# A change to a kernel

A Trainium2 kernel in Tile for eight cores. Each change is traced through the code before it is run; then its result is given, and at the end why.

## The inputs

From the reference program:

~~~python
kernel_name = 'mk_seq_postln_d1_jaxref_r2_29f903'
_drawn_inputs = setup_float32
def setup_float32(seed: int=0):
    np.random.seed(seed)
    _w = jnp.asarray
    def _L0_attn_setup():
        import jax, jax.numpy as jnp
        import numpy as np
        B, S, D = (8, 2048, 512)
        H, DK, DV, L = (8, 64, 64, 128)
        key = jax.random.key(0)
        ks = jax.random.split(key, 6)
        x = jax.random.normal(ks[0], (B, S, D), dtype=jnp.float32)
        sd = 1.0 / np.sqrt(D)
        Wq = jax.random.normal(ks[1], (D, H * DK), dtype=jnp.float32) * sd
        Wk = jax.random.normal(ks[2], (D, H * DK), dtype=jnp.float32) * sd
        Wv = jax.random.normal(ks[3], (D, H * DV), dtype=jnp.float32) * sd
        betas = jax.random.normal(ks[4], (1, H, 1, DV), dtype=jnp.float32)
        Wo = jax.random.normal(ks[5], (H * DV, D), dtype=jnp.float32) * (1.0 / np.sqrt(H * DV))
        return {'x': x, 'Wq': Wq, 'Wk': Wk, 'Wv': Wv, 'betas': betas, 'Wo': Wo}
    _L0_attn_in = _L0_attn_setup()
    def _L0_ffn_setup():
        import jax, jax.numpy as jnp
        import numpy as np
        EPS = 1e-05
        def _quantize(W):
            gamma = jnp.mean(jnp.abs(W))
            return jnp.clip(jnp.round(W / (gamma + EPS)), -1.0, 1.0)
        key = jax.random.key(0)
        k_x, k_w1, k_b1, k_w2, k_b2 = jax.random.split(key, 5)
        n_embd = 512
        d_ff = 4 * n_embd
        B, S = (4, 2048)
        bound1 = 1.0 / np.sqrt(n_embd)
        bound2 = 1.0 / np.sqrt(d_ff)
        x = jax.random.normal(k_x, (B, S, n_embd), dtype=jnp.float32)
        W1 = jax.random.uniform(k_w1, (d_ff, n_embd), jnp.float32, -bound1, bound1)
        b1 = jax.random.uniform(k_b1, (d_ff,), jnp.float32, -bound1, bound1)
        W2 = jax.random.uniform(k_w2, (n_embd, d_ff), jnp.float32, -bound2, bound2)
        b2 = jax.random.uniform(k_b2, (n_embd,), jnp.float32, -bound2, bound2)
        return {'x': x, 'W1': W1, 'b1': b1, 'W2': W2, 'b2': b2}
    _L0_ffn_in = _L0_ffn_setup()
    _d = {'L0_attn_x': _L0_attn_in['x'], 'L0_attn_Wq': _L0_attn_in['Wq'], 'L0_attn_Wk': _L0_attn_in['Wk'], 'L0_attn_Wv': _L0_attn_in['Wv'], 'L0_attn_betas': _L0_attn_in['betas'], 'L0_attn_Wo': _L0_attn_in['Wo'], 'L0_ffn_W1': _L0_ffn_in['W1'], 'L0_ffn_b1': _L0_ffn_in['b1'], 'L0_ffn_W2': _L0_ffn_in['W2'], 'L0_ffn_b2': _L0_ffn_in['b2']}
    _x0 = _d['L0_attn_x']
    _d['L0_attn_x'] = jax.random.normal(jax.random.fold_in(jax.random.key(0), 1), (8, 1024, 512), dtype=_x0.dtype)
    del _x0
    return _d
def setup_float32(seed=0):
    import zlib
    import numpy as np
    out = dict(_drawn_inputs(seed))
    spreads = {}
    factors = {'L0_ffn_b1': 43.484, 'L0_ffn_b2': 64.0}
    for name, (base, spread) in spreads.items():
        noise = np.random.default_rng([zlib.crc32(name.encode()), seed]).standard_normal(out[name].shape)
        drawn = base * np.exp(spread * noise) if base else spread * noise
        out[name] = jnp.asarray(drawn.astype(out[name].dtype))
    for name, factor in factors.items():
        out[name] = (out[name] * factor).astype(out[name].dtype)
    return out
def setup_inputs():
    return {k: jnp.asarray(v).astype(jnp.bfloat16) for k, v in setup_float32(0).items()}
~~~

## The kernel

This version passes the check below.

~~~python
from concourse import bass, mybir
from concourse.masks import make_identity
from concourse.libnrt import PhysicalAddress, logical_to_physical_core_id
from concourse.replica_groups import get_dma_mask_from_physical
BF = mybir.dt.bfloat16
F32 = mybir.dt.float32
ALU = mybir.AluOpType
ACT = mybir.ActivationFunctionType
AX = mybir.AxisListType
ENG = mybir.EngineType
GROUPS = [list(range(8))]
MESH = ("core_a", "core_b", "hbm")
EPS = 1e-5
def input_shard_spec():
    return {
        "L0_attn_x": (MESH, None, None),
        "L0_ffn_W1": (MESH, None),
        "L0_ffn_W2": (None, MESH),
    }
def kernel(tc, ins, outs):
    nc = tc.nc
    x, out = ins["L0_attn_x"], outs[0]
    W1, W2 = ins["L0_ffn_W1"], ins["L0_ffn_W2"]
    b1, b2, betas = ins["L0_ffn_b1"], ins["L0_ffn_b2"], ins["L0_attn_betas"]
    NCH, D, NH = 8, 512, 8
    from contextlib import ExitStack
    with ExitStack() as es:
        const = es.enter_context(tc.sbuf_pool(name="const", bufs=1))
        work = es.enter_context(tc.sbuf_pool(name="work", bufs=2))
        stat = es.enter_context(tc.sbuf_pool(name="stat", bufs=4))
        dram = es.enter_context(tc.tile_pool(name="dram", bufs=1, space=bass.MemoryType.DRAM))
        ps = es.enter_context(tc.psum_pool(name="ps", bufs=1))
        def mm_ps():
            return ps.tile([128, 512], F32, name="mm", bufs=5)
        def tr_ps():
            t = ps.tile([128, 4, 128], BF, name="tr", bufs=2)
            return t
        nc.scalar.preload_act_table_set("natural_log_exp_and_others")
        xn = const.tile([128, NCH, D], BF, name="xn")
        xr = x.rearrange("o (c p) d -> p (o c) d", p=128)
        w1s = const.tile([128, 2, 512], BF, name="w1s")
        w2s = const.tile([128, 4, 256], BF, name="w2s")
        wq = const.tile([128, 4, 512], BF, name="wq")
        wk = const.tile([128, 4, 512], BF, name="wk")
        wv = const.tile([128, 4, 512], BF, name="wv")
        wo = const.tile([128, 4, 512], BF, name="wo")
        for i in range(2):
            nc.sync.dma_start(out=xn[:, 2 * i:2 * i + 2, :], in_=xr[:, 2 * i:2 * i + 2, :])
        for w, nm in ((wk, "Wk"), (wq, "Wq")):
            for i in range(2):
                sl = slice(i * 256, i * 256 + 256)
                nc.sync.dma_start(out=w[:, :, sl], in_=ins["L0_attn_" + nm].rearrange("(k p) n -> p k n", p=128)[:, :, sl])
        gb = const.tile([128, 8, 64], BF, name="gb")
        gpb = const.tile([128, 4, 64], BF, name="gpb")
        b1n = const.tile([16, 128], BF, name="b1n")
        b2b = const.tile([128, 512], BF, name="b2b")
        bet = betas.rearrange("o h l d -> (o l) h d")
        bet2 = betas.rearrange("o (j q) l d -> (o l) q j d", q=2)
        nc.sync.dma_start(out=wv[:], in_=ins["L0_attn_Wv"].rearrange("(k p) n -> p k n", p=128))
        nc.sync.dma_start(out=w1s[:], in_=W1.rearrange("(t p) d -> p t d", p=128))
        nc.sync.dma_start(out=w2s[:], in_=W2.rearrange("(t p) f -> p t f", p=128))
        nc.sync.dma_start(out=gb[:], in_=bet.to_broadcast([128, 8, 64]))
        nc.sync.dma_start(out=gpb[0:64], in_=bet2[:, 0].to_broadcast([64, 4, 64]))
        nc.sync.dma_start(out=gpb[64:128], in_=bet2[:, 1].to_broadcast([64, 4, 64]))
        nc.sync.dma_start(out=xn[:, 4:8, :], in_=xr[:, 4:8, :])
        nc.sync.dma_start(out=wo[:], in_=ins["L0_attn_Wo"].rearrange("(k p) n -> p k n", p=128))
        nc.sync.dma_start(out=b1n[:], in_=b1.rearrange("(t p) -> t p", p=128))
        nc.sync.dma_start(out=b2b[:], in_=b2.rearrange("(o d) -> o d", o=1).to_broadcast([128, 512]))
        wz = const.tile([128, 512], BF, name="wz")
        nc.vector.memset(wz[:], 0.0)
        ident = const.tile([128, 128], BF, name="ident")
        make_identity(nc, ident[:])
        ones = const.tile([128, 128], F32, name="ones")
        nc.vector.memset(ones[:], 1.0)
        sel = const.tile([128, 4, 128], BF, name="sel")
        for q in range(2):
            r = slice(q * 64, q * 64 + 4)
            nc.vector.tensor_copy(out=sel[r], in_=ident[r, r].unsqueeze(2).to_broadcast([4, 4, 128]))
        mneg = [const.tile([128, 68], BF, name=f"mneg{i}") for i in range(2)]
        vb = [const.tile([128, 8, 65], BF, name=f"vb{i}") for i in range(3)]
        v2b = [const.tile([128, 8, 65], BF, name=f"v2b{i}") for i in range(3)]
        for t in mneg:
            nc.gpsimd.memset(t[:], 0.0)
        for t in vb + v2b:
            nc.gpsimd.memset(t[:, :, 64:65], 1.0)
        z0l = const.tile([1, 128], BF, name="z0l")
        nc.vector.memset(z0l[:], 1.0)
        z0r = const.tile([1, 4, 65], BF, name="z0r")
        nc.vector.memset(z0r[:], 0.0)
        nc.vector.memset(z0r[:, :, 64:65], 1.0 / 64)
        epst = const.tile([128, 1], F32, name="epst")
        nc.vector.memset(epst[:], EPS)
        gd = const.tile([128, 8, 64], BF, name="gd")
        gm = const.tile([128, 4, 65], F32, name="gm")
        nc.gpsimd.memset(gm[:], 1.0)
        def sigm(dst, b, sgn, name):
            n = list(b.shape)
            e = work.tile(n, F32, name=name, bufs=1)
            nc.vector.scalar_tensor_tensor(out=e[:], in0=b, scalar=-1.0, in1=b, op0=ALU.mult, op1=ALU.min)
            nc.scalar.activation(e[:], e[:], ACT.Exp)
            nc.scalar.activation(e[:], e[:], ACT.Ln, bias=1.0)
            m = work.tile(n, F32, name="r1")
            nc.vector.tensor_scalar(out=m[:], in0=b, scalar1=-sgn, scalar2=0.0, op0=ALU.mult, op1=ALU.max)
            nc.vector.tensor_tensor(out=e[:], in0=e[:], in1=m[:], op=ALU.add)
            nc.scalar.activation(dst, e[:], ACT.Exp, scale=-1.0)
        asum = const.tile([128, 2], F32, name="asum")
        asall = const.tile([128, 8, 2], F32, name="asall")
        wraw = const.tile([128, 2, 8, 128], BF, name="wraw")
        wqt = const.tile([128, 2, 1024], BF, name="wqt")
        wall = [const.tile([128, 8, 1024], BF, name=f"wall{i}") for i in range(2)]
        w1t = wall[0][:].rearrange("p r (c f) -> p r c f", c=4)
        w2t = wall[1][:].rearrange("p r (t d) -> p (r t) d", t=2)
        b1c = const.tile([128, 16], F32, name="b1c")
        def wprep_sums():
            nc.vector.tensor_reduce(out=asum[:, 0:1], in_=w1s[:], axis=AX.XY, op=ALU.add, apply_absolute_value=True)
            nc.vector.tensor_reduce(out=asum[:, 1:2], in_=w2s[:], axis=AX.XY, op=ALU.add, apply_absolute_value=True)
            with tc.collective(replica_groups=GROUPS, shared_outs=[asall[:]], sems=1) as cc:
                inc = cc.remote_dma_broadcast_einops(asall[:], asum[:], remote_sem=cc.sems[0], repeat="R p f -> S p R f")
                cc.wait_inc(cc.sems[0], inc, acquire=[asall[:]])
        def wprep_xpose(m, g):
            tp = tr_ps()
            for j in range(4):
                k = g * 4 + j
                if m == 0:
                    dc, ft = k // 2, k % 2
                    src = w1s[:, ft, dc * 128:(dc + 1) * 128]
                else:
                    ft, dc = k // 4, k % 4
                    src = w2s[:, dc, ft * 128:(ft + 1) * 128]
                nc.tensor.transpose(tp[:, j, :], src, ident[:])
            nc.scalar.copy(out=wraw[:, m, g * 4:g * 4 + 4, :], in_=tp[:])
        def wprep_quant():
            s2 = const.tile([128, 2], F32, name="s2")
            nc.vector.tensor_reduce(out=s2[:], in_=asall[:].rearrange("p r k -> p k r"), axis=AX.X, op=ALU.add)
            gps = mm_ps()
            nc.tensor.matmul(gps[:, 0:2], lhsT=ones[:], rhs=s2[:], start=True, stop=True)
            thr = const.tile([128, 2, 2], F32, name="thr")
            nc.vector.tensor_scalar(out=thr[:, 0, :], in0=gps[:, 0:2], scalar1=0.5 / (2048 * 512), scalar2=0.5 * EPS, op0=ALU.mult, op1=ALU.add)
            nc.vector.tensor_scalar(out=thr[:, 1, :], in0=thr[:, 0, :], scalar1=-1.0, scalar2=None, op0=ALU.mult)
            for m in range(2):
                src = wraw[:, m].rearrange("p a b -> p (a b)")
                ta = work.tile([128, 1024], BF, name="ta", bufs=1)
                nc.vector.tensor_scalar(out=ta[:], in0=src, scalar1=thr[:, 0, m:m + 1], scalar2=None, op0=ALU.is_gt)
                tb = work.tile([128, 1024], BF, name="tb", bufs=1)
                nc.vector.tensor_scalar(out=tb[:], in0=src, scalar1=thr[:, 1, m:m + 1], scalar2=None, op0=ALU.is_lt)
                nc.vector.tensor_tensor(out=wqt[:, m, :], in0=ta[:], in1=tb[:], op=ALU.subtract)
                with tc.collective(replica_groups=GROUPS, shared_outs=[wall[m][:]], sems=1) as cc:
                    inc = cc.remote_dma_broadcast_einops(wall[m][:], wqt[:, m, :], remote_sem=cc.sems[0], repeat="R p f -> S p R f")
                    cc.wait_inc(cc.sems[0], inc, acquire=[wall[m][:]])
            b1p = tr_ps()
            nc.tensor.transpose(b1p[:, 0, 0:16], b1n[:], ident[0:16, 0:16])
            nc.vector.tensor_copy(out=b1c[:], in_=b1p[:, 0, 0:16])
        xT = const.tile([128, 4, 1024], BF, name="xT")
        qT = [const.tile([128, 4, 512], BF, name=f"qT{i}") for i in range(2)]
        kT = [const.tile([128, 4, 512], BF, name=f"kT{i}") for i in range(2)]
        y = const.tile([128, NCH, 512], BF, name="y")
        yT = const.tile([128, 4, 1024], BF, name="yT")
        memp = ps.tile([128, 4, 65], F32, name="memp")
        def layernorm(pre, dst, on_act):
            st = stat.tile([128, 6], F32, name="bst")
            nc.vector.bn_stats(out=st[:], in_=pre)
            mv = stat.tile([128, 2], F32, name="bmv")
            nc.vector.bn_aggr(out=mv[:], in_=st[:])
            rs = stat.tile([128, 1], F32, name="brs")
            nc.scalar.activation(rs[:], mv[:, 1:2], ACT.Ln, bias=epst[:])
            nc.scalar.activation(rs[:], rs[:], ACT.Exp, scale=-0.5)
            if on_act:
                nm = stat.tile([128, 1], F32, name="bnm")
                nc.vector.tensor_scalar(out=nm[:], in0=mv[:, 0:1], scalar1=rs[:, 0:1], scalar2=-1.0, op0=ALU.mult, op1=ALU.mult)
                nc.scalar.activation(dst, pre, ACT.Identity, bias=nm[:], scale=rs[:])
            else:
                nc.vector.tensor_scalar(out=dst, in0=pre, scalar1=mv[:, 0:1], scalar2=rs[:, 0:1], op0=ALU.subtract, op1=ALU.mult)
        sqs, sks = [None] * 2, [None] * 2
        def xpose(c):
            tp = tr_ps()
            for k in range(4):
                nc.tensor.transpose(tp[:, k, :], xn[:, c, k * 128:(k + 1) * 128], ident[:])
            nc.scalar.copy(out=xT[:, :, c * 128:(c + 1) * 128], in_=tp[:])
        def project(half, which, pr):
            hs = slice(half * 512, half * 512 + 512)
            w, dst, sdst = (wk, kT[half], sks[half]) if which else (wq, qT[half], sqs[half])
            p = mm_ps()
            for k in range(4):
                nc.tensor.matmul(p[:], lhsT=w[:, k, pr * 128:(pr + 1) * 128], rhs=xT[:, k, hs], start=k == 0, stop=k == 3)
            nc.scalar.copy(out=dst[:, pr, :], in_=p[:])
            e = work.tile([128, 512], BF, name="elu")
            nc.vector.tensor_scalar(out=e[:], in0=dst[:, pr, :], scalar1=0.0, scalar2=None, op0=ALU.min)
            nc.scalar.activation(e[:], e[:], ACT.Exp)
            nc.vector.scalar_tensor_tensor(out=sdst[:, pr, :], in0=dst[:, pr, :], scalar=1.0, in1=e[:], op0=ALU.add, op1=ALU.max)
        mem_prev = [None]
        class Chunk:
            pass
        def at_scores(k):
            c, half, cs = k.c, k.c // 4, k.cs
            k.mn = mneg[c % 2]
            S = [mm_ps() for q in range(2)]
            for pr in range(4):
                for q in range(2):
                    r = slice(q * 64, q * 64 + 64)
                    nc.tensor.matmul(S[q][:, pr * 128:pr * 128 + 128], lhsT=qT[half][r, pr, cs], rhs=kT[half][r, pr, cs], start=True, stop=True)
            for q in range(2):
                nc.vector.tensor_reduce(out=k.mn[:, q * 64:q * 64 + 4], in_=S[q][:].rearrange("p (a b) -> p a b", a=4), axis=AX.X, op=ALU.max, negate=True)
        def at_values(k):
            c = k.c
            p = mm_ps()
            for j in range(4):
                nc.tensor.matmul(p[:], lhsT=xT[:, j, c * 128:c * 128 + 128], rhs=wv[:, j, :], start=j == 0, stop=j == 3)
            k.v, k.v2 = vb[c % 3], v2b[c % 3]
            nc.scalar.copy(out=k.v[:, :, 0:64], in_=p[:].rearrange("p (h d) -> p h d", h=8))
            nc.gpsimd.tensor_tensor(out=k.v2[:, :, 0:64], in0=k.v[:, :, 0:64], in1=gd[:], op=ALU.mult)
        def at_maxt(k):
            tp = tr_ps()
            nc.tensor.transpose(tp[0:68, 0, :], k.mn[:], ident[:])
            k.mT = work.tile([68, 128], BF, name="mT")
            nc.vector.tensor_copy(out=k.mT[:], in_=tp[0:68, 0, :])
        def at_skt(k):
            if k.c == NCH - 1:
                return
            skT = sks[k.c // 4]
            tp = tr_ps()
            for pr in range(4):
                nc.tensor.transpose(tp[:, pr, :], skT[:, pr, k.cs], ident[:])
            k.sk = work.tile([128, 512], BF, name="sk")
            nc.vector.tensor_copy(out=k.sk[:], in_=tp[:].rearrange("p a b -> p (a b)"))
        def at_probs(k):
            half, cs = k.c // 4, k.cs
            ST = [mm_ps() for q in range(2)]
            for pr in range(4):
                for q in range(2):
                    r = slice(q * 64, q * 64 + 64)
                    nc.tensor.matmul(ST[q][:, pr * 128:pr * 128 + 128], lhsT=kT[half][r, pr, cs], rhs=qT[half][r, pr, cs], start=pr == 0, stop=False, skip_group_check=True)
            for pr in range(4):
                for q in range(2):
                    r = slice(q * 64, q * 64 + 4)
                    nc.tensor.matmul(ST[q][:, pr * 128:pr * 128 + 128], lhsT=sel[r, pr, :], rhs=k.mT[r, :], start=False, stop=True, skip_group_check=True)
            k.PT = work.tile([128, 2, 512], BF, name="PT")
            for q in range(2):
                nc.scalar.activation(k.PT[:, q, :], ST[q][:], ACT.Exp, scale=0.125)
        def normed(dst, ps2, stname):
            for q in range(2):
                a3 = ps2[q][:, 0:260].rearrange("p (a b) -> p a b", b=65)
                ra = stat.tile([128, 4], F32, name=stname)
                nc.vector.reciprocal(out=ra[:], in_=a3[:, :, 64])
                nc.vector.tensor_tensor(out=dst[:, :, q, :], in0=a3[:, :, 0:64], in1=ra[:].unsqueeze(2).to_broadcast([128, 4, 64]), op=ALU.mult)
        def at_read(k):
            if k.c == 0:
                return
            mem = mem_prev[0]
            k.tA = work.tile([128, 4, 2, 64], BF, name="tA")
            A = [mm_ps() for q in range(2)]
            for pr in range(4):
                for q in range(2):
                    r = slice(q * 64, q * 64 + 64)
                    nc.tensor.matmul(A[q][:, pr * 65:pr * 65 + 65], lhsT=sqs[k.c // 4][r, pr, k.cs], rhs=mem[r, pr, :], start=True, stop=True)
            normed(k.tA, A, "ra")
        def at_write(k):
            if k.c == NCH - 1:
                return
            if k.c == 0:
                nc.tensor.matmul(memp[:].rearrange("p a b -> p (a b)"), lhsT=z0l[:], rhs=z0r[:].rearrange("p a b -> p (a b)"), start=True, stop=False, skip_group_check=True)
            for pr in range(4):
                for q in range(2):
                    h = 2 * pr + q
                    nc.tensor.matmul(memp[q * 64:q * 64 + 64, pr, :], lhsT=k.sk[:, h * 64:h * 64 + 64], rhs=k.v[:, h, :], start=False, stop=False, skip_group_check=True)
            mem = work.tile([128, 4, 65], BF, name="mem")
            nc.vector.tensor_tensor(out=mem[:], in0=memp[:], in1=gm[:], op=ALU.mult)
            mem_prev[0] = mem
        def at_local(k):
            B = [mm_ps() for q in range(2)]
            tB = work.tile([128, 4, 2, 64], BF, name="tB")
            for q in range(2):
                for pr in range(4):
                    nc.tensor.matmul(B[q][:, pr * 65:pr * 65 + 65], lhsT=k.PT[:, q, pr * 128:pr * 128 + 128], rhs=k.v2[:, 2 * pr + q, :], start=True, stop=True)
            normed(tB, B, "rb")
            k.att = tB
            if k.c > 0:
                k.att = work.tile([128, 4, 2, 64], BF, name="att")
                nc.vector.tensor_tensor(out=k.att[:], in0=k.tA[:], in1=tB[:], op=ALU.add)
        def at_attt(k):
            tp = tr_ps()
            for pr in range(4):
                nc.tensor.transpose(tp[:, pr, :], k.att[:, pr].rearrange("p q d -> p (q d)"), ident[:])
            k.aT = work.tile([128, 4, 128], BF, name="aT")
            nc.scalar.copy(out=k.aT[:], in_=tp[:])
        def at_out(k):
            p = mm_ps()
            nc.tensor.matmul(p[:], lhsT=ident[:], rhs=xn[:, k.c, :], start=True, stop=False)
            for pr in range(4):
                nc.tensor.matmul(p[:], lhsT=k.aT[:, pr, :], rhs=wo[:, pr, :], start=False, stop=pr == 3)
            layernorm(p[:], y[:, k.c, :], True)
        def at_yt(k):
            tp = tr_ps()
            for j in range(4):
                nc.tensor.transpose(tp[:, j, :], y[:, k.c, j * 128:(j + 1) * 128], ident[:])
            nc.scalar.copy(out=yT[:, :, k.c * 128:k.c * 128 + 128], in_=tp[:])
        FG = [(0, 2), (2, 6), (6, 8)]
        hts = {}
        def ffn1(g, ft):
            c0, c1 = FG[g]
            n = (c1 - c0) * 128
            if ft == 0:
                hts[g] = work.tile([128, 16, 512], BF, name="hT")
            hT = hts[g]
            p = mm_ps()
            for j in range(4):
                nc.tensor.matmul(p[:, 0:n], lhsT=w1t[:, ft // 2, j, (ft % 2) * 128:(ft % 2) * 128 + 128], rhs=yT[:, j, c0 * 128:c1 * 128], start=j == 0, stop=j == 3)
            if ft % 2 == 0:
                nc.scalar.activation(hT[:, ft, 0:n], p[:, 0:n], ACT.Relu, bias=b1c[:, ft:ft + 1])
            else:
                nc.vector.tensor_scalar(out=hT[:, ft, 0:n], in0=p[:, 0:n], scalar1=b1c[:, ft:ft + 1], scalar2=0.0, op0=ALU.add, op1=ALU.max)
        f2 = {}
        def ffn2(c, part):
            g = [i for i, (a, b) in enumerate(FG) if a <= c < b][0]
            cs = slice((c - FG[g][0]) * 128, (c - FG[g][0]) * 128 + 128)
            hT = hts[g]
            if part == 0:
                yb = work.tile([128, 512], BF, name="yb")
                nc.gpsimd.tensor_tensor(out=yb[:], in0=y[:, c, :], in1=b2b[:], op=ALU.add)
                f2[c] = mm_ps()
                f2[c, 1] = yb
            p = f2[c]
            for ft in range(part * 4, part * 4 + 4):
                nc.tensor.matmul(p[:], lhsT=hT[:, ft, cs], rhs=w2t[:, ft, :], start=ft == 0, stop=False)
            if part < 3:
                return
            nc.tensor.matmul(p[:], lhsT=ident[:], rhs=f2[c, 1][:], start=False, stop=True)
            o = work.tile([128, 512], BF, name="o", bufs=3)
            layernorm(p[:], o[:], False)
            send(c, o)
        recv = dram.tile([8, 7, 128, 512], BF, name="recv")
        outr = out.rearrange("b (c p) d -> c b p d", p=128)
        occ = [None]
        def send(c, o):
            cc = occ[0]
            for arm in tc.SwitchCoreId([ENG.Pool, ENG.SP], n=128):
                rank = arm.logical % 8
                root = logical_to_physical_core_id(arm.logical - rank, arm.node_id_4, trn_type="TRN2")
                if rank == 0:
                    nc.sync.dma_start(out=outr[c, 0], in_=o[:])
                    cc.wait_entry_barrier(synchronizes=[recv[c]])
                    total = 0
                    for s in range(1, 8):
                        sp = logical_to_physical_core_id(arm.logical + s, arm.node_id_4, trn_type="TRN2")
                        total += bin(get_dma_mask_from_physical(sp, root)).count("1")
                    cc.wait_inc(cc.sems[c], total, acquire=[recv[c]])
                    nc.sync.dma_start(out=outr[c, 1:8], in_=recv[c])
                else:
                    pa = PhysicalAddress.from_phys(root, node_id=arm.node_id_4)
                    cc.remote_dma(recv[c, rank - 1], o[:], remote_sem=cc.sems[c], pid=pa.pnc, routing_id=pa.rid,
                                  dma_engine_mask=get_dma_mask_from_physical(arm.pa.phys, root))
        for half in range(2):
            sqs[half] = work.tile([128, 4, 512], BF, name="sqT")
            sks[half] = work.tile([128, 4, 512], BF, name="skT")
        ev = []
        def at(t, fn, *a):
            ev.append((t, len(ev), fn, a))
        for c in range(NCH):
            k = Chunk()
            k.c, k.cs = c, slice((c % 4) * 128, (c % 4) * 128 + 128)
            for dt, fn in ((0, at_scores), (0.2, at_values), (2, at_maxt), (2.1, at_skt), (3, at_probs), (3.1, at_read), (3.2, at_write),
                           (5, at_local), (7, at_attt), (8.1, at_out), (10.5, at_yt)):
                at(4 * c + dt, fn, k)
        t = 0.3
        for m in range(2):
            for g in range(2):
                at(t, wprep_xpose, m, g)
                t += 0.01
        at(1.5, wprep_quant)
        for i, c in enumerate(range(4, 8)):
            at(0.5 + 0.5 * i, xpose, c)
        for i in range(8):
            at(2.5 + 1.6 * i, project, 1, 1 - i // 4, i % 4)
        f0 = [(ffn1, 0, ft) for ft in range(16)] + [(ffn2, c, p) for c in range(0, 2) for p in range(4)]
        t = 16.4
        for f in f0:
            at(t, *f)
            t += 0.5 if f[0] is ffn1 else 1.0
        f1 = [(ffn1, 1, ft) for ft in range(16)] + [(ffn2, c, p) for c in range(2, 6) for p in range(4)]
        t = 32.3
        for f in f1:
            at(t, *f)
            t += 0.5
        f1 = [(ffn1, 2, ft) for ft in range(16)] + [(ffn2, c, p) for c in range(6, 8) for p in range(4)]
        t = 60
        for f in f1:
            at(t, *f)
            t += 0.5
        ev.sort(key=lambda e: e[:2])
        with tc.manual_schedule(engines={ENG.PE, ENG.Activation, ENG.DVE}):
            warm = mm_ps()
            for i in range(12):
                nc.tensor.matmul(warm[:], lhsT=wz[:, 0:128], rhs=wz[:], start=True, stop=True)
            for c in range(4):
                xpose(c)
            for pr in range(4):
                project(0, 1, pr)
            for pr in range(4):
                project(0, 0, pr)
        with tc.manual_schedule(engines={ENG.PE}):
            sigm(gd[:], gb[:], -1.0, "ta")
            sigm(gm[:, :, 0:64], gpb[:], 1.0, "tb")
            wprep_sums()
            for e in [e for e in ev if e[0] < 16]:
                e[2](*e[3])
            with tc.collective(replica_groups=GROUPS, shared_outs=[recv[:]], sems=8) as cc:
                occ[0] = cc
                for e in [e for e in ev if e[0] >= 16]:
                    e[2](*e[3])
~~~

## The check

Each version is built for the chip and then run in the instruction-level simulator with its race detector on. The run must end, and the outputs must be finite and agree with the reference within bounds. A version can fail by a data race, a semaphore race, a deadlock, NaN or inf, wrong values, a read of memory that it has not written, or a refusal by the build. The simulator fills memory that was never written with NaN and refuses most reads of bytes that still belong to an earlier tile. Tile gives a tile its slot at its first write; tiles of one tag take their slots in the order in which the code first writes them, while other ready work may be reordered; a deadlock over slots is found when the kernel is built.

## Change 1, to the kernel above

~~~diff
--- before.py
+++ after.py
@@ -31,9 +31,9 @@
         dram = es.enter_context(tc.tile_pool(name="dram", bufs=1, space=bass.MemoryType.DRAM))
         ps = es.enter_context(tc.psum_pool(name="ps", bufs=1))
         def mm_ps():
-            return ps.tile([128, 512], F32, name="mm", bufs=5)
+            return ps.tile([128, 512], F32, name="mm", bufs=7)
         def tr_ps():
-            t = ps.tile([128, 4, 128], BF, name="tr", bufs=2)
+            t = ps.tile([128, 8, 128], BF, name="mm", bufs=7)
             return t
         nc.scalar.preload_act_table_set("natural_log_exp_and_others")
         xn = const.tile([128, NCH, D], BF, name="xn")
@@ -128,7 +128,7 @@
                     ft, dc = k // 4, k % 4
                     src = w2s[:, dc, ft * 128:(ft + 1) * 128]
                 nc.tensor.transpose(tp[:, j, :], src, ident[:])
-            nc.scalar.copy(out=wraw[:, m, g * 4:g * 4 + 4, :], in_=tp[:])
+            nc.scalar.copy(out=wraw[:, m, g * 4:g * 4 + 4, :], in_=tp[:, 0:4, :])
         def wprep_quant():
             s2 = const.tile([128, 2], F32, name="s2")
             nc.vector.tensor_reduce(out=s2[:], in_=asall[:].rearrange("p r k -> p k r"), axis=AX.X, op=ALU.add)
@@ -175,14 +175,18 @@
             tp = tr_ps()
             for k in range(4):
                 nc.tensor.transpose(tp[:, k, :], xn[:, c, k * 128:(k + 1) * 128], ident[:])
-            nc.scalar.copy(out=xT[:, :, c * 128:(c + 1) * 128], in_=tp[:])
-        def project(half, which, pr):
+            nc.scalar.copy(out=xT[:, :, c * 128:(c + 1) * 128], in_=tp[:, 0:4, :])
+        def project(half, which, pr, elu=True):
             hs = slice(half * 512, half * 512 + 512)
-            w, dst, sdst = (wk, kT[half], sks[half]) if which else (wq, qT[half], sqs[half])
+            w, dst = (wk, kT[half]) if which else (wq, qT[half])
             p = mm_ps()
             for k in range(4):
                 nc.tensor.matmul(p[:], lhsT=w[:, k, pr * 128:(pr + 1) * 128], rhs=xT[:, k, hs], start=k == 0, stop=k == 3)
             nc.scalar.copy(out=dst[:, pr, :], in_=p[:])
+            if elu:
+                project_elu(half, which, pr)
+        def project_elu(half, which, pr):
+            dst, sdst = (kT[half], sks[half]) if which else (qT[half], sqs[half])
             e = work.tile([128, 512], BF, name="elu")
             nc.vector.tensor_scalar(out=e[:], in0=dst[:, pr, :], scalar1=0.0, scalar2=None, op0=ALU.min)
             nc.scalar.activation(e[:], e[:], ACT.Exp)
@@ -221,7 +225,7 @@
             for pr in range(4):
                 nc.tensor.transpose(tp[:, pr, :], skT[:, pr, k.cs], ident[:])
             k.sk = work.tile([128, 512], BF, name="sk")
-            nc.vector.tensor_copy(out=k.sk[:], in_=tp[:].rearrange("p a b -> p (a b)"))
+            nc.vector.tensor_copy(out=k.sk[:], in_=tp[:, 0:4, :].rearrange("p a b -> p (a b)"))
         def at_probs(k):
             half, cs = k.c // 4, k.cs
             ST = [mm_ps() for q in range(2)]
@@ -281,7 +285,7 @@
             for pr in range(4):
                 nc.tensor.transpose(tp[:, pr, :], k.att[:, pr].rearrange("p q d -> p (q d)"), ident[:])
             k.aT = work.tile([128, 4, 128], BF, name="aT")
-            nc.scalar.copy(out=k.aT[:], in_=tp[:])
+            nc.scalar.copy(out=k.aT[:], in_=tp[:, 0:4, :])
         def at_out(k):
             p = mm_ps()
             nc.tensor.matmul(p[:], lhsT=ident[:], rhs=xn[:, k.c, :], start=True, stop=False)
@@ -292,7 +296,7 @@
             tp = tr_ps()
             for j in range(4):
                 nc.tensor.transpose(tp[:, j, :], y[:, k.c, j * 128:(j + 1) * 128], ident[:])
-            nc.scalar.copy(out=yT[:, :, k.c * 128:k.c * 128 + 128], in_=tp[:])
+            nc.scalar.copy(out=yT[:, :, k.c * 128:k.c * 128 + 128], in_=tp[:, 0:4, :])
         FG = [(0, 2), (2, 6), (6, 8)]
         hts = {}
         def ffn1(g, ft):
@@ -357,26 +361,28 @@
         for c in range(NCH):
             k = Chunk()
             k.c, k.cs = c, slice((c % 4) * 128, (c % 4) * 128 + 128)
-            for dt, fn in ((0, at_scores), (0.2, at_values), (2, at_maxt), (2.1, at_skt), (3, at_probs), (3.1, at_read), (3.2, at_write),
-                           (5, at_local), (7, at_attt), (8.1, at_out), (10.5, at_yt)):
+            for dt, fn in ((0, at_scores), (0.2, at_values), (1.3, at_skt), (2, at_maxt), (3, at_probs), (3.1, at_read), (3.2, at_write),
+                           (5.2, at_local), (8, at_attt), (9.3, at_out), (12.2, at_yt)):
                 at(4 * c + dt, fn, k)
-        t = 0.3
-        for m in range(2):
-            for g in range(2):
-                at(t, wprep_xpose, m, g)
-                t += 0.01
-        at(1.5, wprep_quant)
+        at(0.25, sigm, gd[:], gb[:], -1.0, "ta")
+        at(0.3, sigm, gm[:, :, 0:64], gpb[:], 1.0, "tb")
+        for pr in range(4):
+            at(0.4, project_elu, 0, 0, pr)
+        at(1.4, wprep_sums)
         for i, c in enumerate(range(4, 8)):
-            at(0.5 + 0.5 * i, xpose, c)
+            at(1.5 + i, xpose, c)
+        for i in range(4):
+            at(3.6 + i, wprep_xpose, i // 2, i % 2)
+        at(8.5, wprep_quant)
         for i in range(8):
-            at(2.5 + 1.6 * i, project, 1, 1 - i // 4, i % 4)
+            at(5.6 + 1.3 * i, project, 1, 1 - i // 4, i % 4)
         f0 = [(ffn1, 0, ft) for ft in range(16)] + [(ffn2, c, p) for c in range(0, 2) for p in range(4)]
-        t = 16.4
+        t = 16.6
         for f in f0:
             at(t, *f)
             t += 0.5 if f[0] is ffn1 else 1.0
         f1 = [(ffn1, 1, ft) for ft in range(16)] + [(ffn2, c, p) for c in range(2, 6) for p in range(4)]
-        t = 32.3
+        t = 32.6
         for f in f1:
             at(t, *f)
             t += 0.5
@@ -393,13 +399,11 @@
             for c in range(4):
                 xpose(c)
             for pr in range(4):
-                project(0, 1, pr)
-            for pr in range(4):
-                project(0, 0, pr)
+                project(0, 1, pr, False)
+            for pr in range(4):
+                project(0, 0, pr, False)
+                project_elu(0, 1, pr)
         with tc.manual_schedule(engines={ENG.PE}):
-            sigm(gd[:], gb[:], -1.0, "ta")
-            sigm(gm[:, :, 0:64], gpb[:], 1.0, "tb")
-            wprep_sums()
             for e in [e for e in ev if e[0] < 16]:
                 e[2](*e[3])
             with tc.collective(replica_groups=GROUPS, shared_outs=[recv[:]], sems=8) as cc:
~~~

### Trace

1. The diff, hunk by hunk:
 - `mm_ps`: tag "mm" goes from 5 slots to 7. `tr_ps`: tile becomes [128, 8, 128] BF under tag "mm", 7 slots; tag "tr" disappears.
 - `wprep_xpose`, `xpose`, `at_skt`, `at_attt`, `at_yt`: the evacuating copy reads `tp[:, 0:4, :]`.
 - `project` gains `elu=True`; its tail becomes `project_elu`, which writes `sks`/`sqs` and uses tag "elu".
 - Per-chunk times: `at_skt` 2.1 to 1.3, `at_local` 5 to 5.2, `at_attt` 7 to 8, `at_out` 8.1 to 9.3, `at_yt` 10.5 to 12.2.
 - The two `sigm` calls (writing `gd`, and `gm[:, :, 0:64]`) become events at 0.25 and 0.3. Query `project_elu` for half 0 is at 0.4, `wprep_sums` at 1.4, `xpose` 4..7 at 1.5..4.5, `wprep_xpose` at 3.6..6.6, `wprep_quant` at 8.5, half-1 `project` at 5.6 + 1.3i.
 - The ffn starts move to 16.6 and 32.6.
 - The warm block calls `project` with `False` and `project_elu(0, 1, pr)`. The direct `sigm` and `wprep_sums` calls leave the second block.

2. PSUM space. An "mm" F32 tile is 512 * 4 = 2048 bytes per partition. The new transpose tile is 8 * 128 * 2 = 2048 bytes. Seven slots are seven banks, and `memp` (4 * 65 * 4 = 1040 bytes) is padded to one more: 8 banks, which is the trn2 PSUM. It fits exactly.

3. Transpose reads. Four transposes write `tp[:, 0..3, :]`, and each copy now reads `tp[:, 0:4, :]`, so blocks 4..7 stay unwritten and unread. `at_maxt` reads `tp[0:68, 0, :]`, written by its one transpose. `b1p[:, 0, 0:16]` is likewise written and then read. In `at_skt` the rearranged slice is 512 wide, matching `k.sk`. Every BF run is even and starts on a 4-byte boundary, so the Trainium skill's page "PSUM — Partial Sum Buffer" has each element land at its own address. These reads close.

4. Can a shared tag of 7 starve? `at_scores`, `at_probs`, `at_read` and `at_local` take two tiles each and evacuate them in the same function. An `ffn2` accumulator lives from part 0 to part 3, for example from 24.6 to 27.6 for chunk 0. Only one such accumulator is open at a time, because the list runs all four parts of a chunk before the next. That leaves six slots for short-lived tiles, each with its evacuation in the same event. No cycle of holders appears.

5. `project_elu` in the warm block. `project(0, 1, pr, False)` runs for pr = 0..3 and writes `kT[0]`. Then `project(0, 0, pr, False)` writes `qT[0][:, pr, :]` and `project_elu(0, 1, pr)` reads `kT[0][:, pr, :]` and writes `sks[0][:, pr, :]`. `sks[half]` was assigned before the block. After pr = 3 all of `sks[0]` is written, so `at_skt` for chunk 0 at 1.3 reads written bytes. `sqs[0]` is filled at 0.4, and its first reader is `at_read` for chunk 1 at 4 + 3.1 = 7.1. Both close.

6. Half 1. The last of `xpose` 4..7 is at 4.5, before the first `project(1, 1, 0)` at 5.6. The eighth `project` is at 5.6 + 9.1 = 14.7, before `at_scores` for chunk 4 at 16. `at_values` for chunk 4 at 16.2 reads `xT` written by 4.5. Closed.

7. The `sigm` events. Which instruction first reads `gd`? It is in `at_values`: `nc.gpsimd.tensor_tensor(out=k.v2[:, :, 0:64], in0=k.v[:, :, 0:64], in1=gd[:], op=ALU.mult)`. For chunk 0 its time is 4*0 + 0.2 = 0.2. The writer is `at(0.25, sigm, gd[:], gb[:], -1.0, "ta")`. The list is sorted by `ev.sort(key=lambda e: e[:2])`, so the start is 0 `at_scores`, 0.2 `at_values`, 0.25 `sigm` for `gd`, 0.3 `sigm` for `gm`.

8. Could another line fill `gd` earlier? Its declaration is `gd = const.tile([128, 8, 64], BF, name="gd")`. The memset after it is `nc.gpsimd.memset(gm[:], 1.0)`, which covers `gm`, not `gd`. `gb` is loaded by DMA, but that is the source `b` of `sigm`. The only write to `gd` is the last line of `sigm`, `nc.scalar.activation(dst, e[:], ACT.Exp, scale=-1.0)`. Before the change the direct `sigm` call stood ahead of the event loop; that call is deleted.

9. Could scheduling put the write first anyway? Dependencies are traced in code order. With the read of `gd` traced first, the later write is a write after read, and must wait for that read. Reordering therefore cannot supply the value to chunk 0; on every schedule GpSimd reads all 512 columns of `gd` before its first write. A tile also receives its slot at its first write, so at this read `gd` has no written contents at all.

10. `gm` by comparison: `sigm` at 0.3 precedes its first reader, `at_write` for chunk 0 at 3.2, and the memset supplies column 64. That one is in order.

11. Weights. `wprep_sums` at 1.4 precedes `wprep_quant` at 8.5; the four `wprep_xpose` at 3.6, 4.6, 5.6 and 6.6 fill `wraw` before it. `ffn1` group 0 starts at 16.6, after `wall` and `b1c`.

12. The later stages. `at_yt` for chunk 1 is at 16.2, before 16.6. For chunk 5 it is at 32.2, before `ffn1` group 1 at 32.6. For chunk 7 it is at 40.2, before 60. `vb[c % 3]` is rewritten at 4c + 12.2, after `at_local` at 4c + 5.2. `att` is read at 4c + 8, and the allocation of its second successor is later. Nothing further fails here.

13. Weighing: the bank budget, transpose slices, ELU split and later times hold. The certain fault is the first `at_values`, at 0.2, reading `gd` ahead of its sole writer at 0.25. It is met before any result leaves the chip; NaN in `v2` would only be a consequence of it. The forecast is a failure as a read of never-written memory.

Verdict before the run: it reads memory that it has not written, or goes out of bounds (chance of passing: 3 in 100).

### Result

The version read memory that it had not written, or went out of bounds.

~~~text
concourse.bass_interp.WorkerFailure: Worker process crashed during simulation: 2 (exit code 1), 7 (exit code 1)
Worker 2 raised RuntimeError: Attempt to read data for sbuf tensor gd_171 (id: 32) accessed memory that's uninitialized
(The other workers' errors are in this exception's `raised`, and on stderr.)
~~~

## Trying a fix

Step 7 already found this fault. The `gd_171` of worker 2's message is the `gd` that `at_values` of chunk 0 reads at 0.2, before `sigm` at 0.25. Workers 2 and 7 crashed; the error of worker 7 is not printed. The first read needs `sigm` placed before it.

~~~diff
--- before.py
+++ after.py
@@ -365,5 +365,5 @@
                            (5.2, at_local), (8, at_attt), (9.3, at_out), (12.2, at_yt)):
                 at(4 * c + dt, fn, k)
-        at(0.25, sigm, gd[:], gb[:], -1.0, "ta")
+        at(0.15, sigm, gd[:], gb[:], -1.0, "ta")
         at(0.3, sigm, gm[:, :, 0:64], gpb[:], 1.0, "tb")
         for pr in range(4):
~~~

At 0.15 the `sigm` that fills `gd` is traced after `at_scores` of chunk 0 and before `at_values` at 0.2, so the GpSimd read depends on a full write. It uses no PSUM tile and adds no allocation: PSUM stays at 8 banks, and tag "ta" is still used before `wprep_quant`. The remaining risk is a second fault hidden by the first, in the shared seven-slot tag or the moved collective; the code shows none. Chance of passing: 90 in 100.

The patched version passed the check.

The run confirms that `gd` is now written before `at_values` reads it and that the simulator finds no second fault; the patched version was not run on a chip. It is a cure: the product of chunk 0 now depends on the finished `sigm`. Both `sigm` calls stay timed events, so no part of the change is given up. The event for `gm` needs no mending.

## Why change 1 failed

The deciding rule is the stated check, which refuses a read of unwritten memory, applied to the code order that the sorted list gives. Before the change, the direct `sigm` call ahead of the event loop protected the read, whatever the event times were.

On a chip (not run) chunk 0 would multiply its values by whatever bytes lay in `gd`, so its result would be harmed too.

The trace in hindsight. Steps 7 to 9 decided it, and they hold: no earlier write, and a dependency that runs the wrong way for reordering to help.

Step 4's "Only one such accumulator is open at a time" holds on a recount. Group 0 runs `ffn2` from 16.6 + 8 = 24.6 through 31.6, group 1 from 32.6 + 8 = 40.6 through 48.1, and group 2 from 60 + 8 = 68 through 71.5. Each runs one chunk at a time, and they do not overlap. Step 12's times (16.2, 32.2, 40.2) hold too.

The patched version settles the doubts over eight PSUM banks and the shared "mm" tag for the build and simulator.

To carry over. When straight-line setup calls become timed entries in a sorted event list, compare each moved writer's time with the earliest event that reads its buffer, here 0.25 against 0.2.
